# Filler matmuls at three idle spots of the TensorE stream, and the gate arithmetic moved from a prologue into early rounds of the attention loop

A Trainium2 kernel in raw Bass, reviewed for correctness before it was run.

## The reference

~~~python
import numpy as np
import jax
import jax.numpy as jnp
def _softmax(x, axis=-1):
    return jax.nn.softmax(x, axis=axis)
def _gelu(x):
    return jax.nn.gelu(x, approximate=True)
def _silu(x):
    return jax.nn.silu(x)
def _sigmoid(x):
    return jax.nn.sigmoid(x)
def _layernorm(x, axis=-1, eps=1e-05):
    m = jnp.mean(x, axis=axis, keepdims=True)
    v = jnp.var(x, axis=axis, keepdims=True)
    return (x - m) / jnp.sqrt(v + eps)
def _scatter_add(tgt, idx, src, axis=0):
    return tgt.at[idx].add(src)
def _segment_sum(src, seg, n):
    return jax.ops.segment_sum(src, seg, n)
kernel_name = 'mk_adaln_d1_jaxref_r4_1a3681'
def setup_inputs(seed: int=0):
    np.random.seed(seed)
    _w = jnp.asarray
    def _L0_attn_setup():
        import jax, jax.numpy as jnp
        import numpy as np
        DIM = 256
        NUM_HEADS = 16
        DIM_HEAD = DIM // NUM_HEADS
        NORM = DIM_HEAD ** (-0.5)
        key = jax.random.key(seed)
        k0, k1, k2, k3 = jax.random.split(key, 4)
        B, N = (2, 512)
        x = jax.random.normal(k0, (B, N, DIM), dtype=jnp.float32)
        Wq = jax.random.normal(k1, (NUM_HEADS, DIM_HEAD, DIM_HEAD), dtype=jnp.float32) * DIM_HEAD ** (-0.5)
        Wp = jax.random.normal(k2, (DIM, DIM), dtype=jnp.float32) * DIM ** (-0.5)
        bp = jax.random.normal(k3, (DIM,), dtype=jnp.float32) * 0.01
        return {'x': x, 'Wq': Wq, 'Wp': Wp, 'bp': bp}
    _L0_attn_in = _L0_attn_setup()
    def _L0_ffn_setup():
        import jax, jax.numpy as jnp
        import numpy as np
        B, S, H, F, G = (8, 512, 256, 1024, 128)
        EPS = 1e-05
        def _dequant(q, scales, g):
            K, N = q.shape
            w = (q.astype(jnp.float32) - 128.0).reshape(K // g, g, N) * scales[:, None, :]
            return w.reshape(K, N)
        key = jax.random.key(seed)
        ks = jax.random.split(key, 8)
        x = jax.random.normal(ks[0], (B, S, H), dtype=jnp.float32)
        ln_gamma = jnp.ones((H,), jnp.float32)
        ln_beta = jnp.zeros((H,), jnp.float32)
        fc1_q = jax.random.randint(ks[1], (H, F), 0, 64, dtype=jnp.int32)
        fc2_q = jax.random.randint(ks[2], (F, H), 0, 64, dtype=jnp.int32)
        fc1_scales = jax.random.uniform(ks[3], (H // G, F), jnp.float32) * 0.02 + 0.001
        fc2_scales = jax.random.uniform(ks[4], (F // G, H), jnp.float32) * 0.02 + 0.001
        fc1_bias = jax.random.normal(ks[5], (F,), jnp.float32) * 0.02
        fc2_bias = jax.random.normal(ks[6], (H,), jnp.float32) * 0.02
        return {'x': x, 'ln_gamma': ln_gamma, 'ln_beta': ln_beta, 'fc1_q': fc1_q, 'fc1_scales': fc1_scales, 'fc1_bias': fc1_bias, 'fc2_q': fc2_q, 'fc2_scales': fc2_scales, 'fc2_bias': fc2_bias}
    _L0_ffn_in = _L0_ffn_setup()
    _L0_c = _w((lambda *s: np.random.randn(*s).astype(np.float32) * 0.05)(1, 256))
    _L0_wmod = _w((lambda *s: np.random.randn(*s).astype(np.float32) * 0.05)(256, 6 * 256) * 256 ** (-0.5))
    _d = {'L0_attn_x': _L0_attn_in['x'], 'L0_attn_Wq': _L0_attn_in['Wq'], 'L0_attn_Wp': _L0_attn_in['Wp'], 'L0_attn_bp': _L0_attn_in['bp'], 'L0_ffn_ln_gamma': _L0_ffn_in['ln_gamma'], 'L0_ffn_ln_beta': _L0_ffn_in['ln_beta'], 'L0_ffn_fc1_q': _L0_ffn_in['fc1_q'], 'L0_ffn_fc1_scales': _L0_ffn_in['fc1_scales'], 'L0_ffn_fc1_bias': _L0_ffn_in['fc1_bias'], 'L0_ffn_fc2_q': _L0_ffn_in['fc2_q'], 'L0_ffn_fc2_scales': _L0_ffn_in['fc2_scales'], 'L0_ffn_fc2_bias': _L0_ffn_in['fc2_bias'], 'L0_c': _L0_c, 'L0_wmod': _L0_wmod}
    _x0 = _d['L0_attn_x']
    _d['L0_attn_x'] = jax.random.normal(jax.random.fold_in(jax.random.key(seed), 1), (1, 4096, 256), dtype=_x0.dtype)
    del _x0
    return _d
def reference(L0_attn_x, L0_attn_Wq, L0_attn_Wp, L0_attn_bp, L0_ffn_ln_gamma, L0_ffn_ln_beta, L0_ffn_fc1_q, L0_ffn_fc1_scales, L0_ffn_fc1_bias, L0_ffn_fc2_q, L0_ffn_fc2_scales, L0_ffn_fc2_bias, L0_c, L0_wmod):
    def _L0_attn_ref(x, Wq, Wp, bp):
        import jax, jax.numpy as jnp
        import numpy as np
        DIM = 256
        NUM_HEADS = 16
        DIM_HEAD = DIM // NUM_HEADS
        NORM = DIM_HEAD ** (-0.5)
        B, N, D = x.shape
        xh = x.reshape(B, N, NUM_HEADS, DIM_HEAD)
        q = jnp.einsum('bnhd,hed->bnhe', xh, Wq)
        scores = jnp.einsum('bnhe,bmhe->bhnm', q, q)
        scores = scores / NORM
        attn = jax.nn.softmax(scores, axis=-1)
        res = jnp.einsum('bhnm,bmhe->bnhe', attn, q)
        y = res.reshape(B, N, D)
        y = y @ Wp.T + bp
        return y
    def _L0_ffn_ref(x, ln_gamma, ln_beta, fc1_q, fc1_scales, fc1_bias, fc2_q, fc2_scales, fc2_bias):
        import jax, jax.numpy as jnp
        import numpy as np
        B, S, H, F, G = (8, 512, 256, 1024, 128)
        EPS = 1e-05
        def _dequant(q, scales, g):
            K, N = q.shape
            w = (q.astype(jnp.float32) - 128.0).reshape(K // g, g, N) * scales[:, None, :]
            return w.reshape(K, N)
        residual = x
        mu = jnp.mean(x, axis=-1, keepdims=True)
        var = jnp.mean(jnp.square(x - mu), axis=-1, keepdims=True)
        h = (x - mu) * jax.lax.rsqrt(var + EPS) * ln_gamma + ln_beta
        hf = h.reshape(-1, H)
        w1 = _dequant(fc1_q, fc1_scales, G)
        y = hf @ w1 + fc1_bias
        y = jax.nn.silu(y)
        w2 = _dequant(fc2_q, fc2_scales, G)
        z = y @ w2 + fc2_bias
        return residual + 0.5 * z.reshape(residual.shape)
    x = L0_attn_x
    mod = (_silu(L0_c) @ L0_wmod).reshape(L0_c.shape[0], 6, 1, -1)
    sa, ca, ga, sb, cb, gb = (mod[:, 0], mod[:, 1], mod[:, 2], mod[:, 3], mod[:, 4], mod[:, 5])
    ga = (2 * (ga >= 0) - 1) * jnp.maximum(jnp.abs(ga), 0.25)
    gb = (2 * (gb >= 0) - 1) * jnp.maximum(jnp.abs(gb), 0.25)
    h = _layernorm(x, axis=-1) * (1 + ca) + sa
    x = x + ga * _L0_attn_ref(h, L0_attn_Wq, L0_attn_Wp, L0_attn_bp)
    h = _layernorm(x, axis=-1) * (1 + cb) + sb
    x = x + gb * _L0_ffn_ref(h, L0_ffn_ln_gamma, L0_ffn_ln_beta, L0_ffn_fc1_q, L0_ffn_fc1_scales, L0_ffn_fc1_bias, L0_ffn_fc2_q, L0_ffn_fc2_scales, L0_ffn_fc2_bias)
    return x
_drawn_inputs = setup_inputs
def setup_inputs(seed=0):
    import zlib
    import numpy as np
    out = dict(_drawn_inputs(seed))
    spreads = {'L0_ffn_ln_gamma': (1.0, 0.2), 'L0_ffn_ln_beta': (0.0, 0.1)}
    factors = {'L0_attn_bp': 50.467, 'L0_ffn_fc1_bias': 64.0, 'L0_ffn_fc2_bias': 64.0}
    for name, (base, spread) in spreads.items():
        noise = np.random.default_rng([zlib.crc32(name.encode()), seed]).standard_normal(out[name].shape)
        drawn = base * np.exp(spread * noise) if base else spread * noise
        out[name] = jnp.asarray(drawn.astype(out[name].dtype))
    for name, factor in factors.items():
        out[name] = (out[name] * factor).astype(out[name].dtype)
    return out
~~~

## The kernel before

This version passed the check below.

Parts that the change does not touch are left out, as marked.

~~~python
from contextlib import ExitStack
import concourse.bass as bass
from concourse import mybir
F32, F16, BF16, I32 = mybir.dt.float32, mybir.dt.float16, mybir.dt.bfloat16, mybir.dt.int32
ALU = mybir.AluOpType
ACT = mybir.ActivationFunctionType
AX = mybir.AxisListType
P = 128
BANK = 512
N, D = 4096, 256
H, E = 16, 16
F = 1024
EPS = 1e-5
TILES = N // P
HALF = N // 2
DC = D // P
FT = F // P
GT = BANK // P
G = N // BANK
E1 = E + 1
KEEP = E - 2
KAPPA_BITS = 13
KAPPA = float(1 << KAPPA_BITS)
REACH = 120.0
Q_HEADS = 4
Q_GROUPS = H // Q_HEADS
GROUPS = G * Q_GROUPS
STEPS = TILES // 2
PAIRS = STEPS * Q_HEADS
S_RING, P_RING, K_RING = 3, 12, 4
K_STEPS = STEPS // 4
K_PAIRS = K_STEPS * Q_HEADS
FILL_K, FILL_Q, FILL_SHIFT = 16 * 8, 16 * 8, 16 * 2
RSQRT_STEPS = 12
SIZES = [3] * 21 + [1]
ENDS = [sum(SIZES[:r + 1]) for r in range(len(SIZES))]
STARTS = [0] + ENDS[:-1]
UNITS = [0, 0] + [2 - r % 2 for r in range(2, len(SIZES))]
WEIGHED = [sum(UNITS[:r + 1]) for r in range(len(SIZES))]
PLACE_ROUND = range(1, len(SIZES), 2)
SLOTS = len(PLACE_ROUND)
TURN_ATT, PROJECT, TURN_Z2, UP, DOWN = 0, 2, 10, 12, 28
ROUNDS = len(SIZES)
P_ROUNDS = P_RING // S_RING
# ... lines 45 to 57 left out
EXPS, COPIES = exp_order()
# ... lines 59 to 63 left out
    return gg * PAIRS + STARTS[r] + i if i < SIZES[r] else pair_in(gg, r - 1, i)
def seat(gg, r, i):
    at, gone = ROUNDS * gg + r, None
    for back in range(at - P_ROUNDS, -1, -P_ROUNDS):
        g, q = divmod(back, ROUNDS)
        if i < SIZES[q]:
            gone = g * PAIRS + STARTS[q] + i
            break
    return S_RING * (at % P_ROUNDS) + i, gone
class Scope:
    def __init__(self, ctx, nc, stage):
        self.nc, self.stage, self.stack = nc, stage, ctx.enter_context(ExitStack())
    def take(self, name, words):
        return self.stack.enter_context(self.nc.sbuf_tensor(f"{self.stage}_{name}", [P, words], F32))[:, :]
    def banks(self, name, n):
        return self.stack.enter_context(self.nc.psum_tensor(f"{self.stage}_{name}", [P, n, BANK], F32))[:, :, :]
    def close(self):
        self.stack.close()
def wait(eng, semaphore, value):
    if value > 0:
        eng.wait_ge(semaphore, value)
def rsqrt_guess(dve, y, v, work, step, n):
    shifted, v_eps = work[:, 0, :], work[:, 2, :]
    k = n * RSQRT_STEPS
    dve.tensor_scalar(v_eps, v, EPS, None, ALU.add).then_inc(step, 1)
    dve.wait_ge(step, k + 1)
    dve.tensor_scalar(shifted.bitcast(I32), v_eps.bitcast(I32), 1, None, ALU.logical_shift_right).then_inc(step, 1)
    dve.wait_ge(step, k + 2)
    dve.tensor_scalar(y.bitcast(I32), shifted.bitcast(I32), -1.0, float(0x5F3759DF), ALU.mult, ALU.add).then_inc(step, 1)
def rsqrt_steps(dve, y, work, step, n, steps):
    square, v_eps = work[:, 1, :], work[:, 2, :]
    k = n * RSQRT_STEPS
    for i in steps:
        dve.wait_ge(step, k + (3 + 3 * i))
        dve.tensor_tensor(square, y, y, ALU.mult).then_inc(step, 1)
        dve.wait_ge(step, k + (4 + 3 * i))
        dve.scalar_tensor_tensor(out=square, in0=square, scalar=-0.5, in1=v_eps, op0=ALU.mult, op1=ALU.mult).then_inc(step, 1)
        dve.wait_ge(step, k + (5 + 3 * i))
        dve.scalar_tensor_tensor(out=y, in0=square, scalar=1.5, in1=y, op0=ALU.add, op1=ALU.mult).then_inc(step, 1)
def rsqrt(dve, y, v, work, step, n):
    rsqrt_guess(dve, y, v, work, step, n)
    rsqrt_steps(dve, y, work, step, n, range(3))
    dve.wait_ge(step, (n + 1) * RSQRT_STEPS)
def adaln_layer(nc, x, wq_t, wp_t, bp, gamma, beta, fc1_q, fc1_s, fc1_b, fc2_q, fc2_s, fc2_b,
                c_in, wmod, eye, out):
    ctx = ExitStack()
    def sb(name, shape, dt=F32):
        return ctx.enter_context(nc.sbuf_tensor(name, shape, dt))
    def sem(name):
        return ctx.enter_context(nc.semaphore(name))
    with ctx:
        parts_dram = nc.dram_tensor("parts_dram", [2, D, N], F16, kind="Internal").ap()
        shift_dram = nc.dram_tensor("shift_dram", [2, H, N], F16, kind="Internal").ap()
# ... lines 117 to 233 left out
        FILL_MAX = 16 * 6
        def load_fall(eng, head, slot):
            rows = bass.ds(head * E, E)
            def put(stack, first, parts, src):
                dst = stack[first * E:(first + parts) * E, bass.ds(slot, 1), :].rearrange("s a n -> s (a n)")
                eng.dma_start(dst, src).then_inc(max_stacks, 16)
            def part(s, times):
                return parts_dram[s:s + 1, rows, :].broadcast_to([times, E, N])
            put(fall_k, 0, 2, part(0, 2))
# ... lines 243 to 247 left out
        with nc.Block() as block:
# ... lines 249 to 300 left out
            def _(act):
                wmod_v = wmod.rearrange("(k p) m -> p k m", p=P)
                act.dma_start(ident[:, :], eye).then_inc(const_in, 16)
                act.dma_start(wmod_sb[:, :, 0:2 * D], wmod_v[:, :, 0:2 * D]).then_inc(mod_in[0], 16)
                act.wait_ge(c_loaded, 16)
# ... lines 306 to 333 left out
                for i in range(2):
                    act.wait_ge(mod_mm, i + 1)
                    act.activation(mod[:, 2 * i:2 * i + 2, :], ps_qf[:, i, :].rearrange("p (s d) -> p s d", s=2), ACT.Copy).then_inc(mod_copied, 1)
                act.wait_ge(shift_split, 1)
                first_shifts(act, 1)
                act.activation(silu_c[:, 2, :], silu_c[:, 0, :], ACT.Exp)
            @block.tensor
            def _(pe):
# ... lines 342 to 355 left out
                    last.then_inc(z_turned, 1)
                def norms(g):
                    pe.wait_ge(sq_ready, g + 1)
                    q, b = g % 4, g // 4
                    for k in range(DC):
                        last = pe.matmul(ps_norm[32 * q:32 * q + 32, b, :], by_head[:, k, :], squares[:, k, :],
                                         start=(k == 0), stop=(k == DC - 1))
                    last.then_inc(norm_mm, 1)
                turn(0)
                pe.wait_ge(bound_step, 4)
                pe.wait_ge(diag_ready, 1)
                for k in range(DC):
                    last = pe.matmul(ps_bound[:, k * P:(k + 1) * P], bound_wide[:, k, :], wq_abs[:, k, :], start=True, stop=True)
                last.then_inc(bound_mm, 1)
                pe.wait_ge(head_step, 3)
                for g in range(G):
                    pe.wait_ge(h_ready, g + 1)
                    wait(pe, part_lo, g)
                    for k in range(DC):
                        last = pe.matmul(ps_qf[:, k, :], wq_diag[:, k, :], h_feat[:, g % 2, k, :], start=True, stop=True)
                    last.then_inc(q_feat_mm, 1)
                    if g + 1 < G:
                        turn(g + 1)
                    if g:
                        norms(g - 1)
                    pe.wait_ge(gains_ready, 1) if g == 0 else pe.wait_ge(v_copied, g)
                    for t in range(GT):
                        for k in range(DC):
                            col = (t % 2) * D + k * P
                            last = pe.matmul(ps_qt[:, t // 2, col:col + P], h_feat[:, g % 2, k, t * P:(t + 1) * P], wq_diag[:, k, :],
                                             start=True, stop=True)
                    last.then_inc(q_tok_mm, 1)
                norms(G - 1)
                pe.wait_ge(top_step, 3)
                pe.transpose(ps_row, top, ident[:, :]).then_inc(top_turned, 1)
                pe.wait_ge(top_step, 4)
                for q in range(4):
                    last = pe.matmul(ps_top[32 * q:32 * q + 32, :], top_row[0:1, :], ones[0:1, 0:1], start=True, stop=True)
                last.then_inc(top_bc, 1)
                pe.wait_ge(mod_in[1], 16)
                pe.wait_ge(wide_ready, 1)
                pe.wait_ge(part_lo, G)
                for i in range(2):
                    for k in range(DC):
                        last = pe.matmul(ps_qf[:, i, :], silu_wide[:, k, :], wmod_sb[:, k, (i + 1) * BANK:(i + 2) * BANK],
                                         start=(k == 0), stop=(k == DC - 1))
                    last.then_inc(mod_mm, 1)
                pe.wait_ge(fits_ready, 1)
                with pe.If(pe.value_load(fits[0:1, 0:1], min_val=0, max_val=1) == 0):
                    pe.wait_ge(mod_copied, 2)
                    with pe.Fori(0, H) as h:
                        with pe.Fori(0, TILES) as t:
                            pe.wait_ge(max_stacks, (h + 1) * FILL_MAX)
                            for half in range(2):
                                pe.wait_ge(half_free[half], h * TILES + (t + 1))
                                for j in range(4 * half, 4 * half + 4):
                                    last = pe.matmul(ps_half[half][:, j % 4, :],
                                                     fall_k[0:64, bass.ds(h % 2, 1), bass.ds(t * P, P)].rearrange("p a n -> p (a n)"),
                                                     fall_q[0:64, bass.ds(h % 2, 1), j * BANK:(j + 1) * BANK].rearrange("p a n -> p (a n)"),
                                                     start=True, stop=True)
                                last.then_inc(row_scores, 1)
                    pe.wait_ge(head_max, H + 1)
                    for tile in range(TILES):
                        g, t = divmod(tile, GT)
                        last = pe.matmul(ps_norm[32 * (g % 4):32 * (g % 4) + H, g // 4, t * P:(t + 1) * P],
                                         row_max[:, tile, :], ident[:, :], start=True, stop=True)
                    last.then_inc(max_turned, 1)
            @block.vector
            def _(dve):
# ... lines 425 to 448 left out
                def half_tops(b):
                    dve.wait_ge(norm_mm, 4 * b + 4)
                    dve.tensor_reduce(half_top[:, b:b + 1], ps_norm[:, b, :], AX.X, ALU.max).then_inc(top_step, 1)
                dve.memset(kappa[0:2, :], -KAPPA).then_inc(kappa_set, 1)
                dve.memset(head_of, 0.0).then_inc(head_step, 1)
                dve.wait_ge(c_exp, 1)
                dve.tensor_scalar(silu_c[:, 2, :], silu_c[:, 1, :], 1.0, None, ALU.add).then_inc(c_step, 1)
                dve.wait_ge(c_step, 2)
                dve.reciprocal(silu_c[:, 1, :], silu_c[:, 2, :]).then_inc(c_step, 1)
# ... lines 458 to 460 left out
                dve.wait_ge(const_in, 16)
                dve.tensor_reduce(in_head, ident[:, :].rearrange("p (h e) -> p h e", e=E), AX.X, ALU.add).then_inc(head_ready, 1)
                stats_of(0)
                stats_of(1)
# ... lines 465 to 467 left out
                dve.tensor_copy(mod_col[:, 0:2], ps_col[:, 0:2]).then_inc(col_ready, 1)
                dve.tensor_scalar(mod_col[:, 2:4], ps_col[:, 2:4], 1.0, None, ALU.add).then_inc(col_ready, 1)
                dve.wait_ge(wq_in, 16)
                dve.wait_ge(head_ready, 1)
# ... lines 472 to 474 left out
                dve.wait_ge(diag_ready, 1)
                dve.scalar_tensor_tensor(out=wq_abs, in0=wq_diag, scalar=-1.0, in1=wq_diag, op0=ALU.mult, op1=ALU.max).then_inc(bound_step, 1)
                dve.wait_ge(col_ready, 2)
                dve.scalar_tensor_tensor(out=bound[:, 0, :], in0=mod_col[:, 2:4], scalar=-1.0, in1=mod_col[:, 2:4], op0=ALU.mult, op1=ALU.max)
                dve.scalar_tensor_tensor(out=bound[:, 1, :], in0=mod_col[:, 0:2], scalar=-1.0, in1=mod_col[:, 0:2],
                                         op0=ALU.mult, op1=ALU.max).then_inc(bound_step, 1)
                dve.wait_ge(bound_step, 2)
                dve.scalar_tensor_tensor(out=bound[:, 1, :], in0=bound[:, 0, :], scalar=16.0, in1=bound[:, 1, :],
                                         op0=ALU.mult, op1=ALU.add).then_inc(bound_step, 1)
                dve.wait_ge(bound_step, 3)
                for k in range(DC):
# ... lines 486 to 494 left out
                dve.wait_ge(bound_mm, 1)
                dve.tensor_reduce(most, ps_bound, AX.X, ALU.max).then_inc(gain_step, 1)
                dve.wait_ge(gain_step, 1)
                dve.tensor_scalar(most, most, 2.0 ** -40, 2.0 ** 60, ALU.max, ALU.min).then_inc(gain_step, 1)
                dve.wait_ge(gain_step, 2)
                dve.tensor_scalar(gain_bits[:, 2:3], most.bitcast(I32), 23, None, ALU.logical_shift_right).then_inc(gain_step, 1)
                dve.wait_ge(gain_step, 3)
                dve.tensor_scalar(gain_bits[:, 0:1], gain_bits[:, 2:3], -1.0, 265.0, ALU.mult, ALU.add)
                dve.tensor_scalar(gain_bits[:, 1:2], gain_bits[:, 2:3], 2.0, -147.0, ALU.mult, ALU.add).then_inc(gain_step, 1)
                dve.wait_ge(gain_step, 4)
                dve.tensor_scalar(gains[:, 0:2].bitcast(I32), gain_bits[:, 0:2], 23, None, ALU.logical_shift_left).then_inc(gains_ready, 1)
                dve.wait_ge(gains_ready, 1)
                stats_of(2)
# ... lines 508 to 525 left out
                dve.wait_ge(top_step, 2)
                dve.tensor_tensor(top, half_top[:, 0:1], half_top[:, 1:2], ALU.max).then_inc(top_step, 1)
                dve.wait_ge(top_turned, 1)
                dve.tensor_reduce(top_row[0:1, :], ps_row.rearrange("p (q h) -> p h q", q=4), AX.X, ALU.max).then_inc(top_step, 1)
                dve.wait_ge(top_step, 4)
                dve.tensor_reduce(peak[0:1, :], top_row[0:1, :], AX.X, ALU.max).then_inc(top_step, 1)
                dve.wait_ge(top_bc, 1)
                dve.tensor_scalar(top_scale, ps_top, 0.25 / (KAPPA * KAPPA), None, ALU.mult).then_inc(scale_ready, 1)
                dve.wait_ge(top_step, 5)
                dve.tensor_scalar(fits[0:1, :], peak[0:1, :], exp_scale[0:1, :], 4.0 * REACH, ALU.mult, ALU.is_le).then_inc(fits_ready, 1)
                dve.wait_ge(fits_ready, 1)
                in_reach = dve.value_load(fits[0:1, 0:1], min_val=0, max_val=1)
                with dve.If(in_reach == 0):
                    for half in range(2):
                        dve.memset(half_max[:, :, half:half + 1], 0.0).then_inc(half_free[half], 1)
                    with dve.Fori(0, H) as h:
                        with dve.Fori(0, TILES) as t:
                            for half in range(2):
                                dve.wait_ge(row_scores, h * (2 * TILES) + t * 2 + (half + 1))
                                dve.tensor_reduce(half_max[:, bass.ds(t, 1), half:half + 1], ps_half[half],
                                                  AX.XY, ALU.max).then_inc(half_free[half], 1)
                        for half in range(2):
                            dve.wait_ge(half_free[half], h * TILES + (TILES + 1))
                        dve.tensor_reduce(row_max[:, :, bass.ds(h, 1)], half_max, AX.X, ALU.max).then_inc(head_max, 1)
                        dve.wait_ge(head_max, h + 1)
                    dve.tensor_scalar(row_max, row_max, 2.0, None, ALU.mult).then_inc(head_max, 1)
                    dve.wait_ge(root_done, 2)
                    dve.memset(root, 0.0).then_inc(head_max, 1)
                    dve.wait_ge(max_turned, 1)
                    dve.wait_ge(head_max, H + 2)
                for b in range(2):
                    dve.wait_ge(root_done, b + 1)
                    dve.scalar_tensor_tensor(out=shift[:, b, :], in0=ps_norm[:, b, :], scalar=0.5 / KAPPA, in1=root[:, b, :],
                                             op0=ALU.mult, op1=ALU.add).then_inc(shift_ready, 1)
                    dve.wait_ge(shift_ready, b + 1)
                    dve.tensor_copy(shift_parts[:, 0, b, :], shift[:, b, :]).then_inc(hi_ready, 1)
# ... lines 562 to 606 left out
        with nc.Block() as block:
# ... lines 608 to 652 left out
            def _(act):
# ... lines 654 to 664 left out
                for gg in range(GROUPS):
                    c, group = divmod(gg, Q_GROUPS)
                    for r in range(ROUNDS):
# ... lines 668 to 670 left out
                        place_free(act, gg, r, both - 1)
                        act.activation(place(gg, r, 0, both), ps_scores[:, 0:2 * both, :], ACT.Exp, scale=scale).then_inc(exps_done, 1)
                        if c > 0 and (group, r) in tanh_in:
                            tanh(c - 1, tanh_in[group, r])
# ... lines 675 to 677 left out
                for half in range(2):
# ... lines 679 to 683 left out
                    for f in range(FT):
                        act.wait_ge(tail_up, FT * half + f + 1)
                        act.activation(hidden[:, f, cols], ps_scores[:, f % 4, 0:D], ACT.Silu, bias=b1_col[:, f:f + 1]).then_inc(tail_hidden, 1)
            @block.tensor
            def _(pe):
# ... lines 689 to 710 left out
                def weigh(gg, unit):
                    j, b = divmod(unit, 2)
                    if unit == 0:
                        pe.wait_ge(sums_cleared, 1) if gg == 0 else pe.wait_ge(group_done, gg)
                    if b == 0:
                        pe.wait_ge(exps_done, max(EXPS[gg * PAIRS + Q_HEADS * j + hq] for hq in range(Q_HEADS)))
                    for hq in range(Q_HEADS):
                        r = next(r for r in range(ROUNDS) if Q_HEADS * j + hq < ENDS[r])
# ... lines 719 to 722 left out
                def by_columns(to, held, moved, start, stop):
                    for q in range(4):
                        last = pe.matmul(to[32 * q:32 * q + 32, :], held[:, 32 * q:32 * q + 32], moved, start=start, stop=stop)
                    return last
                def turn(bank, source):
                    for t in range(GT):
                        for q in range(4):
# ... lines 730 to 732 left out
                def turn_sums(gg):
                    pe.wait_ge(sums_copied, gg + 1)
                    turn(ps_sums, lambda t: sums_sb[:, t * P:(t + 1) * P]).then_inc(sums_turned, 1)
                def turn_att(o, k, bank):
                    turn(bank, lambda t: att[:, t, k * P:(k + 1) * P]).then_inc(att_turned, 1)
                def project(t, to):
                    for k in range(DC):
                        last = by_columns(to, att_feat[:, k, t * P:(t + 1) * P], wp[:, k, :], k == 0, k == DC - 1)
                    last.then_inc(proj_mm, 1)
                def turn_z2(k, bank):
                    turn(bank, lambda t: z2[:, t, k * P:(k + 1) * P]).then_inc(z2_turned, 1)
                def up(f, k, bank):
                    last = by_columns(bank, w1[:, k, f * P:(f + 1) * P], ffn_in[:, k, :], k == 0, k == DC - 1)
                    if k == DC - 1:
# ... lines 747 to 751 left out
                def out_piece(o, s):
# ... lines 753 to 769 left out
                    elif TURN_Z2 <= s < TURN_Z2 + DC:
                        k = s - TURN_Z2
                        pe.wait_ge(z2_ready, o + 1) if k == 0 else pe.wait_ge(fi_ready, 2 * o + 1)
                        turn_z2(k, ps_out)
                    elif UP <= s < UP + DC * FT:
# ... lines 775 to 795 left out
                            scores(gg, r, i)
                        if r == 0 and gg > 0:
                            for unit in range(WEIGHED[-1], 2 * STEPS):
                                weigh(gg - 1, unit)
                        if r == 1 and gg > 0:
                            turn_sums(gg - 1)
                        for unit in range(WEIGHED[r] - UNITS[r], WEIGHED[r]):
                            weigh(gg, unit)
                        if r in PLACE_ROUND and c > 0:
                            out_piece(c - 1, group * SLOTS + r // 2)
                for unit in range(WEIGHED[-1], 2 * STEPS):
                    weigh(GROUPS - 1, unit)
                turn_sums(GROUPS - 1)
                o = G - 1
                pe.wait_ge(group_done, GROUPS)
                for k in range(DC):
                    turn_att(o, k, ps_scores[:, k, :])
                for t in range(GT):
                    if t == 0:
                        pe.wait_ge(af_ready, 2 * o + 2)
                    project(t, [ps_scores[:, 2, :], ps_out][t // 2][:, (t % 2) * D:(t % 2 + 1) * D])
                for half in range(2):
                    cols = slice(half * D, (half + 1) * D)
                    pe.wait_ge(z2_ready, o + half + 1)
                    wait(pe, tail_in, DC * half)
                    for k in range(DC):
                        for t in range(2):
                            last = by_columns(ps_scores[:, 4, k * D + t * P:k * D + (t + 1) * P],
                                              z2[:, 2 * half + t, k * P:(k + 1) * P], ident[:, :], True, True)
                    last.then_inc(tail_turned, 1)
                    pe.wait_ge(tail_in, DC * (half + 1))
                    for f in range(FT):
                        wait(pe, tail_hidden, FT * half + f - 3)
                        for k in range(DC):
                            last = by_columns(ps_scores[:, f % 4, 0:D], w1[:, k, f * P:(f + 1) * P], ffn_in[:, k, cols],
                                              k == 0, k == DC - 1)
                        last.then_inc(tail_up, 1)
                    for t in range(2):
                        for f in range(FT):
                            if t == 0:
                                pe.wait_ge(tail_hidden, FT * half + f + 1)
                            last = by_columns([ps_scores[:, 5, :], ps_out][half][:, t * D:(t + 1) * D],
                                              hidden[:, f, (2 * half + t) * P:(2 * half + t + 1) * P], w2[:, f, :],
# ... lines 839 to 841 left out
            def _(dve):
# ... lines 843 to 845 left out
                def divide(gg):
# ... lines 847 to 854 left out
                    dve.tensor_tensor(att[:, :, cols].rearrange("p t (h e) -> p t h e", h=Q_HEADS), turned[:, :, :, 0:E],
                                      inverse.unsqueeze(3).broadcast_to([P, GT, Q_HEADS, E]), ALU.mult).then_inc(group_done, 1)
                def take_att(o, k, bank):
                    dve.wait_ge(att_turned, 2 * o + k + 1)
                    dve.tensor_copy(att_feat[:, k, :], bank).then_inc(af_ready, 1)
                def residual(o, b, bank):
                    dve.wait_ge(proj_mm, GT * o + 2 * b + 2)
                    if b == 0:
                        dve.wait_ge(xb_ready, o + 1)
                        wait(dve, base_step, 3 * o)
                    dve.tensor_tensor(x1[:, 2 * b:2 * b + 2, :], bank.rearrange("p (t d) -> p t d", d=D),
                                      x_now[:, 2 * b:2 * b + 2, :], ALU.add).then_inc(x1_ready, 1)
                def copy_scores(gg, r):
                    n = gg * PAIRS + STARTS[r] + 2
                    dve.wait_ge(scores_ready, n + 1)
                    place_free(dve, gg, r, 2)
                    dve.tensor_copy(place(gg, r, 2), ps_scores[:, 4:6, :]).then_inc(copied, 1)
                def add_bias(o):
                    dve.wait_ge(xn_in, 16 * (o + 1))
                    dve.tensor_tensor(x_now, x_now, wide(bp_ga[:, :]), ALU.add).then_inc(xb_ready, 1)
                def base_of(o, i):
                    if i == 0:
                        wait(dve, y_stored, 32 * o)
                        if o == 0:
                            dve.wait_ge(shift_stored, 16 * 8)
                        dve.tensor_tensor(base, hid, wide(mod[:, 3, :]), ALU.mult).then_inc(base_step, 1)
                    else:
                        dve.wait_ge(base_step, 3 * o + i)
                        dve.tensor_tensor(base, base, [wide(b2_gb[:, :]), x1][i - 1], ALU.add).then_inc(base_step, 1)
                def bn_stats(src, tiles, done=False):
                    for t in tiles:
# ... lines 886 to 917 left out
                def norms(o, r):
# ... lines 919 to 939 left out
                    elif r == 20:
                        second_norm(o)
                def take_z2(o, k, bank):
                    dve.wait_ge(z2_turned, 2 * o + k + 1)
                    dve.tensor_scalar(ffn_in[:, k, :], bank, gamma_col[:, k:k + 1], beta_col[:, k:k + 1],
                                      ALU.mult, ALU.add).then_inc(fi_ready, 1)
                def take_up(o, f):
                    dve.wait_ge(up_mm, FT * o + f + 1)
                    dve.tensor_scalar(half_in[:, f % 2, :], ps_out, b1_col[:, f:f + 1], 0.5, ALU.add, ALU.mult).then_inc(half_ready, 1)
                def finish_hidden(o, f):
                    dve.wait_ge(tanh_done, FT * o + f + 1)
                    dve.scalar_tensor_tensor(out=hidden[:, f, :], in0=half_tanh[:, f % 2, :], scalar=1.0, in1=half_in[:, f % 2, :],
                                             op0=ALU.add, op1=ALU.mult).then_inc(hidden_ready, 1)
                def finish_y(o, b, bank):
                    dve.wait_ge(down_mm, GT * o + 2 * b + 2)
                    dve.wait_ge(base_step, 3 * o + 3)
                    dve.tensor_tensor(base[:, 2 * b:2 * b + 2, :], bank.rearrange("p (t d) -> p t d", d=D),
                                      base[:, 2 * b:2 * b + 2, :], ALU.add).then_inc(y_ready, 1)
                def after_piece(o, s):
                    if TURN_ATT <= s < TURN_ATT + DC:
                        take_att(o, s - TURN_ATT, ps_out)
                    elif s in (PROJECT + 1, PROJECT + 3):
                        b = (s - PROJECT) // 2
                        residual(o, b, ps_out)
                    elif TURN_Z2 <= s < TURN_Z2 + DC:
                        take_z2(o, s - TURN_Z2, ps_out)
                    elif UP <= s < UP + DC * FT and (s - UP) % DC == DC - 1:
                        take_up(o, (s - UP) // DC)
                    elif s in (DOWN + FT - 1, DOWN + 2 * FT - 1):
                        finish_y(o, (s - DOWN) // FT, ps_out)
                def after_tanh(o, s):
                    if UP <= s < UP + DC * FT and (s - UP) % DC == DC - 1:
                        finish_hidden(o, (s - UP) // DC)
                dve.memset(ps_sums, 0.0).then_inc(sums_cleared, 1)
                dve.wait_ge(mod_copied, 2)
                gates = mod[:, 0:4:3, :]
                dve.tensor_scalar(sign, gates, 0.0, 2.0, ALU.is_ge, ALU.mult).then_inc(mod_step, 1)
                dve.tensor_scalar(negated, gates, -1.0, None, ALU.mult).then_inc(mod_step, 1)
                dve.wait_ge(mod_step, 2)
                dve.tensor_scalar(sign, sign, -1.0, None, ALU.add).then_inc(mod_step, 1)
                dve.tensor_tensor(negated, negated, gates, ALU.max).then_inc(mod_step, 1)
                dve.wait_ge(mod_step, 4)
                dve.scalar_tensor_tensor(out=gates, in0=negated, scalar=0.25, in1=sign, op0=ALU.max, op1=ALU.mult).then_inc(mod_step, 1)
                dve.tensor_scalar(mod[:, 2, :], mod[:, 2, :], 1.0, None, ALU.add).then_inc(mod_step, 1)
                dve.wait_ge(mod_step, 6)
                dve.tensor_scalar(sign[:, 0, :], mod[:, 3, :], 0.5, None, ALU.mult).then_inc(mod_step, 1)
                dve.wait_ge(mod_step, 7)
                def weights(part):
                    if part == 0:
                        dve.wait_ge(weights_in, 160)
                        dve.tensor_tensor(bp_ga[:, :], bp_ga[:, :], mod[:, 0, :], ALU.mult).then_inc(w_step, 1)
                        dve.tensor_tensor(b2_gb[:, :], b2_gb[:, :], sign[:, 0, :], ALU.mult).then_inc(w_step, 1)
                    elif part == 1:
                        for k in range(DC):
                            dve.tensor_tensor(wp[:, k, :], wp[:, k, :], mod[:, 0, :], ALU.mult).then_inc(w_step, 1)
                    elif part in (2, 3):
                        k = part - 2
                        dve.scalar_tensor_tensor(out=w1[:, k, :], in0=w1_int[:, k, :], scalar=-128.0, in1=w1_scale[:, k, :],
                                                 op0=ALU.add, op1=ALU.mult).then_inc(w_step, 1)
                    elif part in (4, 5):
                        rows = slice((part - 4) * FT // 2, (part - 3) * FT // 2)
                        dve.scalar_tensor_tensor(out=w2[:, rows, :], in0=w2_int[:, rows, :], scalar=-128.0, in1=w2_scale[:, rows, :],
                                                 op0=ALU.add, op1=ALU.mult).then_inc(w_step, 1)
                    else:
                        dve.wait_ge(w_step, [8, 12][part - 6])
                        for k in range((part - 6) * FT // 2, (part - 5) * FT // 2):
                            dve.tensor_tensor(w2[:, k, :], w2[:, k, :], sign[:, 0, :], ALU.mult).then_inc(w_step, 1)
                for gg in range(GROUPS):
                    c, group = divmod(gg, Q_GROUPS)
                    for r in range(ROUNDS):
                        if SIZES[r] == 3:
                            copy_scores(gg, r)
                        if r == 0 and gg > 0:
                            copy_sums(gg - 1)
                        if r == 1 and gg > 0:
                            divide(gg - 1)
                        if c > 0:
                            if r - 2 in PLACE_ROUND:
                                after_tanh(c - 1, group * SLOTS + PLACE_ROUND.index(r - 2))
                            elif r == 1 and group > 0:
                                after_tanh(c - 1, group * SLOTS - 1)
                            if r in PLACE_ROUND:
                                after_piece(c - 1, group * SLOTS + PLACE_ROUND.index(r))
                            if group == 0:
                                norms(c - 1, r)
                            if group == 2 and r in (14, 16, 18):
                                base_of(c - 1, (r - 14) // 2)
                        if gg == 1 and 4 <= r < 12:
                            weights(r - 4)
                        if (group, r) == (3, 12):
                            add_bias(c)
                copy_sums(GROUPS - 1)
                divide(GROUPS - 1)
                o = G - 1
                for k in range(DC):
                    take_att(o, k, ps_scores[:, k, :])
                def wide2(v):
                    return v.unsqueeze(1).broadcast_to([P, 2, D])
                def stats_of_half(src, half, r):
                    n = 2 * o + 2 * half + r
                    tiles = range(2 * half, 2 * half + 2)
                    for t in tiles:
                        last = dve.bn_stats(st2[:, t, :], src[:, t, :])
                    last.then_inc(n_stats, 1)
                    dve.wait_ge(n_stats, n + 1)
                    for t in tiles:
                        last = dve.bn_aggr(mo2[:, r, t, :], st2[:, t, :])
                    last.then_inc(n_mom, 1)
                    dve.wait_ge(n_mom, n + 1)
# ... lines 1049 to 1056 left out
                for half in range(2):
# ... lines 1058 to 1062 left out
                    dve.wait_ge(z1_ready, half + 1)
                    dve.tensor_tensor(hid[:, pair, :], z1[:, pair, :], wide2(mod[:, 2, :]), ALU.mult).then_inc(scaled, 1)
                    dve.wait_ge(scaled, 2 * o + half + 1)
                    dve.tensor_tensor(hid[:, pair, :], hid[:, pair, :], wide2(mod[:, 1, :]), ALU.add).then_inc(hid_ready, 1)
                    dve.wait_ge(hid_ready, 2 * o + half + 1)
                    stats_of_half(hid, half, 1)
                    scaled_half(z2, hid, half, 1).then_inc(z2_ready, 1)
                dve.wait_ge(y_stored, 32 * o)
                for half in range(2):
                    pair = slice(2 * half, 2 * half + 2)
                    dve.tensor_tensor(base[:, pair, :], hid[:, pair, :], wide2(mod[:, 3, :]), ALU.mult).then_inc(tail_base, 1)
                    dve.wait_ge(tail_base, 3 * half + 1)
                    dve.tensor_tensor(base[:, pair, :], base[:, pair, :], wide2(b2_gb[:, :]), ALU.add).then_inc(tail_base, 1)
                    dve.wait_ge(tail_base, 3 * half + 2)
                    dve.tensor_tensor(base[:, pair, :], base[:, pair, :], x1[:, pair, :], ALU.add).then_inc(tail_base, 1)
                    dve.wait_ge(tail_base, 3 * half + 3)
                    dve.wait_ge(tail_down, half + 1)
                    dve.tensor_tensor(base[:, pair, :], [ps_scores[:, 5, :], ps_out][half].rearrange("p (t d) -> p t d", d=D),
                                      base[:, pair, :], ALU.add).then_inc(y_ready, 1)
_INS = ['L0_attn_x', 'L0_attn_Wq', 'L0_attn_Wp', 'L0_attn_bp', 'L0_ffn_ln_gamma', 'L0_ffn_ln_beta', 'L0_ffn_fc1_q',
        'L0_ffn_fc1_scales', 'L0_ffn_fc1_bias', 'L0_ffn_fc2_q', 'L0_ffn_fc2_scales', 'L0_ffn_fc2_bias', 'L0_c', 'L0_wmod']
def kernel(**inputs):
# ... lines 1085 to 1094 left out
    args = [nc.dram_tensor(name, a.shape, mybir.dt.from_np(a.dtype), kind="ExternalInput").ap() for name, a in arrays.items()]
    out = nc.dram_tensor("out", (1, N, D), F32, kind="ExternalOutput").ap()
# ... lines 1097 to 1100 left out
~~~

## The change

TensorE idles at three points: before a turn in the first block, while the fit test is worked out, and before the tail's feed-forward. The new `keep_running` issues identity-by-identity matmuls there into scratch PSUM columns, so that the array's clock stays released for the real matmuls that follow. The gate arithmetic on `mod` is also cut into four parts and run in rounds 4 to 7 of group 0. VectorE can then start copying scores at once instead of finishing the gates first.

~~~diff
--- before.py
+++ after.py
@@ -81,8 +81,11 @@
         self.stack.close()
 def wait(eng, semaphore, value):
     if value > 0:
         eng.wait_ge(semaphore, value)
+def keep_running(pe, bank, operand, times):
+    for _ in range(times):
+        pe.matmul(bank, operand, operand, start=True, stop=True)
 def rsqrt_guess(dve, y, v, work, step, n):
     shifted, v_eps = work[:, 0, :], work[:, 2, :]
     k = n * RSQRT_STEPS
     dve.tensor_scalar(v_eps, v, EPS, None, ALU.add).then_inc(step, 1)
@@ -373,8 +376,10 @@
                     wait(pe, part_lo, g)
                     for k in range(DC):
                         last = pe.matmul(ps_qf[:, k, :], wq_diag[:, k, :], h_feat[:, g % 2, k, :], start=True, stop=True)
                     last.then_inc(q_feat_mm, 1)
+                    if g == 2:
+                        keep_running(pe, ps_turn[:, 0, 0:P], ident[:, :], 22)
                     if g + 1 < G:
                         turn(g + 1)
                     if g:
                         norms(g - 1)
@@ -399,8 +404,9 @@
                     for k in range(DC):
                         last = pe.matmul(ps_qf[:, i, :], silu_wide[:, k, :], wmod_sb[:, k, (i + 1) * BANK:(i + 2) * BANK],
                                          start=(k == 0), stop=(k == DC - 1))
                     last.then_inc(mod_mm, 1)
+                keep_running(pe, ps_qf[:, 0, 0:P], ident[:, :], 14)
                 pe.wait_ge(fits_ready, 1)
                 with pe.If(pe.value_load(fits[0:1, 0:1], min_val=0, max_val=1) == 0):
                     pe.wait_ge(mod_copied, 2)
                     with pe.Fori(0, H) as h:
@@ -813,8 +819,9 @@
                 for t in range(GT):
                     if t == 0:
                         pe.wait_ge(af_ready, 2 * o + 2)
                     project(t, [ps_scores[:, 2, :], ps_out][t // 2][:, (t % 2) * D:(t % 2 + 1) * D])
+                keep_running(pe, ps_scores[:, 3, 0:P], ident[:, :], 40)
                 for half in range(2):
                     cols = slice(half * D, (half + 1) * D)
                     pe.wait_ge(z2_ready, o + half + 1)
                     wait(pe, tail_in, DC * half)
@@ -970,21 +977,26 @@
                 def after_tanh(o, s):
                     if UP <= s < UP + DC * FT and (s - UP) % DC == DC - 1:
                         finish_hidden(o, (s - UP) // DC)
                 dve.memset(ps_sums, 0.0).then_inc(sums_cleared, 1)
-                dve.wait_ge(mod_copied, 2)
                 gates = mod[:, 0:4:3, :]
-                dve.tensor_scalar(sign, gates, 0.0, 2.0, ALU.is_ge, ALU.mult).then_inc(mod_step, 1)
-                dve.tensor_scalar(negated, gates, -1.0, None, ALU.mult).then_inc(mod_step, 1)
-                dve.wait_ge(mod_step, 2)
-                dve.tensor_scalar(sign, sign, -1.0, None, ALU.add).then_inc(mod_step, 1)
-                dve.tensor_tensor(negated, negated, gates, ALU.max).then_inc(mod_step, 1)
-                dve.wait_ge(mod_step, 4)
-                dve.scalar_tensor_tensor(out=gates, in0=negated, scalar=0.25, in1=sign, op0=ALU.max, op1=ALU.mult).then_inc(mod_step, 1)
-                dve.tensor_scalar(mod[:, 2, :], mod[:, 2, :], 1.0, None, ALU.add).then_inc(mod_step, 1)
-                dve.wait_ge(mod_step, 6)
-                dve.tensor_scalar(sign[:, 0, :], mod[:, 3, :], 0.5, None, ALU.mult).then_inc(mod_step, 1)
-                dve.wait_ge(mod_step, 7)
+                def modulation(part):
+                    if part == 0:
+                        dve.wait_ge(mod_copied, 2)
+                        dve.tensor_scalar(sign, gates, 0.0, 2.0, ALU.is_ge, ALU.mult).then_inc(mod_step, 1)
+                        dve.tensor_scalar(negated, gates, -1.0, None, ALU.mult).then_inc(mod_step, 1)
+                    elif part == 1:
+                        dve.wait_ge(mod_step, 2)
+                        dve.tensor_scalar(sign, sign, -1.0, None, ALU.add).then_inc(mod_step, 1)
+                        dve.tensor_tensor(negated, negated, gates, ALU.max).then_inc(mod_step, 1)
+                    elif part == 2:
+                        dve.wait_ge(mod_step, 4)
+                        dve.scalar_tensor_tensor(out=gates, in0=negated, scalar=0.25, in1=sign, op0=ALU.max, op1=ALU.mult).then_inc(mod_step, 1)
+                        dve.tensor_scalar(mod[:, 2, :], mod[:, 2, :], 1.0, None, ALU.add).then_inc(mod_step, 1)
+                    else:
+                        dve.wait_ge(mod_step, 6)
+                        dve.tensor_scalar(sign[:, 0, :], mod[:, 3, :], 0.5, None, ALU.mult).then_inc(mod_step, 1)
+                        dve.wait_ge(mod_step, 7)
                 def weights(part):
                     if part == 0:
                         dve.wait_ge(weights_in, 160)
                         dve.tensor_tensor(bp_ga[:, :], bp_ga[:, :], mod[:, 0, :], ALU.mult).then_inc(w_step, 1)
@@ -1023,8 +1035,10 @@
                             if group == 0:
                                 norms(c - 1, r)
                             if group == 2 and r in (14, 16, 18):
                                 base_of(c - 1, (r - 14) // 2)
+                        if gg == 0 and 4 <= r < 8:
+                            modulation(r - 4)
                         if gg == 1 and 4 <= r < 12:
                             weights(r - 4)
                         if (group, r) == (3, 12):
                             add_bias(c)
~~~

## The check

The check is the build for the chip, then a run in the instruction-level simulator with its race detector on. The run must end, and the outputs must be finite and agree with the reference within bounds. The ways it can end:

A. it passes
B. a data race: two accesses to the same memory (SBUF, PSUM or DRAM) that nothing orders, a PSUM bank conflict among them
C. a semaphore race: a wait that different increments can meet, or an increment or clear that is not ordered with a wait and can change what the wait sees
D. deadlock or hang: instructions wait on each other for ever, whether the build finds the cycle, the simulator stops, or the run times out
E. NaN or inf turns up in an output or on the way
F. wrong values: finite, but they differ from the reference by more than the check allows
G. a read of memory that was never written or still holds another tile's data, or an access out of bounds
H. the build refuses the kernel: no space, an operand or instruction that the hardware rules do not allow, or a check of the builder such as low-precision accumulation
I. the chip stops the program with an error

## The review, before the run

**Filler in `ps_qf` (least trusted).** The code just above the filler computes the modulation rows. For `i` in 0, 1 it writes `ps_qf[:, i, :]` and then does `last.then_inc(mod_mm, 1)`. ScalarE is the reader: `act.wait_ge(mod_mm, i + 1)`, then `act.activation(mod[:, 2 * i:2 * i + 2, :], ps_qf[:, i, :]..., ACT.Copy).then_inc(mod_copied, 1)`.

The new line `keep_running(pe, ps_qf[:, 0, 0:P], ident[:, :], 14)` follows the loop directly. It overwrites columns 0 to 127 of bank 0, all 128 partitions, with `start=True`.

The order runs one way only. `mod_mm` holds ScalarE until the product is ready, but nothing holds TensorE until ScalarE has read it. TensorE's last waits before the filler are `mod_in[1]`, `wide_ready` and `part_lo` at G. All three come before the modulation matmuls, and `part_lo` covers only the earlier use of `ps_qf`. `fits_ready` is waited for after the filler.

The release semaphore exists: `pe.wait_ge(mod_copied, 2)`. It stands only inside the `If` for the fallback, after the filler. `mod_copied >= 1` before the filler would have sufficed, since only bank 0 is written.

By time, `mod_mm` reaches 1 after the first pair of matmuls. ScalarE then has only the second pair, two 512-column matmuls, in which to start and finish a 512-column PSUM read. It has other work queued in front of that copy. If the copy is late, `mod[:, 0, 0:128]`, the first half of `ga`, becomes rows of the identity. If it is on time the values are right, but the accesses are still unordered. The Trainium skill's page "PSUM — Partial Sum Buffer" also says that two engines on one bank and quadrant at once is an error, not a stall.

**Filler in `ps_turn` at `g == 2`.** `turn(2)` filled it, and its readers produce `h_feat`. TensorE has already passed `pe.wait_ge(h_ready, 3)` and used both halves of that `h_feat`, so the bank-0 read is over. `turn(3)` then overwrites it on the same engine, and the z_turned increment comes only after that. Safe as far as the shown lines go.

**Filler in `ps_scores[:, 3, 0:P]`.** The last foreign reader of bank 3 is the Exp of round 20 in the last group, since round 21 has one pair and uses banks 0 and 1. The `weigh` calls waited on `exps_done` for every pair. `turn_att` uses banks 0 and 1; `project` uses bank 2 and `ps_out`. The later `up` for f = 3 rewrites bank 3 on TensorE before `tail_up` lets ScalarE read it. Safe.

**Filler operands.** `ident` is [128, 128], already loaded and used earlier by TensorE. The output is 128 fp32 columns in one bank. Each matmul is a closed group with no other group open in its bank. There are no semaphore increments, so no count shifts.

**Moved gates.** Rounds 4, 5, 6 and 7 exist in group 0, because ROUNDS is 22. The increments are 2, 2, 2 and 1, which matches the waits at 2, 4, 6 and 7. The four parts run in order on one queue.

The first shown user of the gated rows is `weights(0)` at gg = 1, round 4. `add_bias(0)` is at gg = 3, and `norms` and `base_of` need c > 0. All are later on VectorE. `mod_copied` reaches 2 in the first block, so part 0 cannot hang. `gates` is only a view, so defining it early reads nothing.

**Numerics.** The gate arithmetic is unchanged, and filler results are never meant to be read.

The fault found is the write of `ps_qf` bank 0 against ScalarE's copy. A detector that works from semaphore order reports it whatever the timing. Wrong values follow only if detection depends on a late copy.

A 4%, B 89%, C 1%, D 1%, E 1%, F 2%, G 1%, H 1%, I 0%

Forecast: B

## The result

The version failed with a data race.

~~~text
PsumBankConflict: PSUM bank conflict (core 0): Activation READ(start_ps) and the earlier PE WRITE(start_ps) both use PSUM bank 2, partitions 0-31, and nothing orders them: the earlier instruction is PE instruction #209 and engine Activation is only synchronized with PE instructions through #199. Two engines may not access one 2048-byte PSUM bank within the same 32-partition quadrant at the same time, reads included and whether or not their bytes overlap (here partitions 0-127 on PE and 0-127 on Activation): the bank is one single-ported RAM per partition and the hardware does not arbitrate. On trn2 the NEFF runs to completion and NRT reports TRAINIUM_NC_ERROR_TYPE_PSUM_COLLISION (NRT_EXEC_COMPLETED_WITH_ERR, code 1004), a colliding read can return corrupted data and a colliding Activation or DVE write is mostly dropped; measured for every pairing of a PE write, an Activation read or write and a DVE read or write in one block, clean across quadrants and across banks. Order the two with a semaphore wait, or put them on different banks. (neuron-cc's scheduler fences such pairs, in a pass concourse does not run; Tile serializes the accesses to each PSUM bank.)
Prior Instruction I-628 :  PE Matmult out=[dt.float32@start_ps_set+1024:[[4096, 128], [1, 128]]] in=[dt.float32@ident_set:[[128, 128], [1, 128]], dt.float32@ident_set:[[128, 128], [1, 128]]] start_tensor_calc=True stop_tensor_calc=True tile_size=(128, 128) tile_position=(0, 0) 
Current Instruction I-354 : ACT Activation wait:S[mod_mm]>=1 out=[dt.float32@mod_set:[[1024, 128], [1, 512]]] in=[dt.float32@start_ps_set+1024:[[4096, 128], [1, 512]], 0, 1, 0] func=ActivationFunctionType.Copy  update:S[mod_copied]++1
~~~

## The repair

A later version passed the same check. Against the failing version:

~~~diff
--- before.py
+++ after.py
@@ -399,19 +399,20 @@
                 last.then_inc(top_bc, 1)
                 pe.wait_ge(mod_in[1], 16)
                 pe.wait_ge(wide_ready, 1)
                 pe.wait_ge(part_lo, G)
                 for i in range(2):
                     for k in range(DC):
                         last = pe.matmul(ps_qf[:, i, :], silu_wide[:, k, :], wmod_sb[:, k, (i + 1) * BANK:(i + 2) * BANK],
                                          start=(k == 0), stop=(k == DC - 1))
                     last.then_inc(mod_mm, 1)
-                keep_running(pe, ps_qf[:, 0, 0:P], ident[:, :], 14)
+                pe.wait_ge(v_copied, G)
+                keep_running(pe, ps_qt[:, 0, 0:P], ident[:, :], 14)
                 pe.wait_ge(fits_ready, 1)
                 with pe.If(pe.value_load(fits[0:1, 0:1], min_val=0, max_val=1) == 0):
                     pe.wait_ge(mod_copied, 2)
                     with pe.Fori(0, H) as h:
                         with pe.Fori(0, TILES) as t:
                             pe.wait_ge(max_stacks, (h + 1) * FILL_MAX)
                             for half in range(2):
                                 pe.wait_ge(half_free[half], h * TILES + (t + 1))
                                 for j in range(4 * half, 4 * half + 4):
~~~

## Why

The fault is `keep_running(pe, ps_qf[:, 0, 0:P], ident[:, :], 14)`, placed directly after the loop that computes the modulation rows. That loop writes `ps_qf[:, i, :]` for `i` in 0 and 1, and each trip ends with `last.then_inc(mod_mm, 1)`.

ScalarE reads the result with `act.wait_ge(mod_mm, i + 1)` and an `ACT.Copy` of `ps_qf[:, i, :]` into `mod`, which increments `mod_copied`. So `mod_mm` makes the read follow the product. Nothing makes the next TensorE write into the same bank follow the read.

The last waits on TensorE before the filler are `mod_in[1]`, `wide_ready` and `part_lo` at `G`. All three stand before the modulation matmuls. `pe.wait_ge(fits_ready, 1)` comes after the filler, and `pe.wait_ge(mod_copied, 2)` comes later still, inside the fallback `If`. Before the change no later TensorE write to `ps_qf` appears in the lines printed of this block for the path that skips the `If`, so no release was needed there.

The message names this pair:

- The prior instruction is a PE matmult with `ident` as both operands, 128 columns wide, at `start_ps_set+1024`. An offset of 1024 fp32 values is two banks of 512, hence "PSUM bank 2", which is `ps_qf[:, 0, :]`.
- The current instruction is the Activation Copy of 512 columns from the same offset, with `wait:S[mod_mm]>=1`. That is the `i = 0` copy.
- ScalarE "is only synchronized with PE instructions through #199", while the write is #209.

The numbers fit if each matmul counts as one instruction. Then #199 is the second matmul of trip `i = 0`, #200 and #201 are trip `i = 1`, and the fillers are #202 to #215. The named write would be the eighth filler. The message does not state its numbering rule, so this is only consistent with it.

The report calls the PE write the earlier access. Whether `mod` held identity rows in that run is not shown, because the conflict is what was reported.

**The repair.** Two lines act together.

- `keep_running(pe, ps_qt[:, 0, 0:P], ident[:, :], 14)` takes the filler out of the bank that ScalarE still has to read. This removes the reported pair. It is a cure, since the shared bank is gone and not merely an ordering that the detector cannot see.
- `pe.wait_ge(v_copied, G)` makes the new target safe. In the group loop TensorE already uses `pe.wait_ge(v_copied, g)` before it rewrites `ps_qt` for each `g` from 1. That makes `v_copied` the release of `ps_qt`, and the value `G` covers the last group. Without the wait the filler could meet the readers of the last group's `ps_qt`. That variant was not run, and the lines that increment `v_copied` are left out.

A smaller change would keep `ps_qf` and put `pe.wait_ge(mod_copied, 1)` before the filler. This was not run. It would hold TensorE idle until the copy is done, in the very gap that the filler is meant to cover.

The other two fillers and the moved gate arithmetic are unchanged by the repair. They are in the version that passed, so they did not cause this failure.

The evidence does not settle why this filler and not the first one is named.

## On a chip

Yes, harm is possible: the Trainium skill's page "PSUM — Partial Sum Buffer" says the hardware does not arbitrate two engines on one bank and quadrant, that the run then ends with error 1004, and that colliding reads mostly get wrong data. The code adds a second harm without any overlap: a filler that finishes before the copy leaves identity rows in the first 128 columns of `ga`. Whether a given chip run hits either depends on timing, which no run above shows.

## The review in hindsight

The review was right about the place and the letter. The deciding step was "The order runs one way only": it set `mod_mm` against the missing reverse wait, and then found `mod_copied` only "inside the `If` for the fallback, after the filler". The tool named the same pair, the filler write and the `i = 0` copy.

One sentence had no support in the printed code: "It has other work queued in front of that copy." The ScalarE lines just before the copy are left out, so what was queued there could not be known. The forecast did not need it, because the accesses are unordered however early the copy starts.

The closing of the other two fillers and of the moved gates agrees with the later version, which keeps them and passes.

## What to carry to other kernels

When a change adds a write to a scratch area, look for the wait that holds the writer until the last reader is done; a producer's semaphore orders only the read after the write. In PSUM compare whole banks per quadrant, not columns: a dummy matmul whose result nobody wants still occupies its bank. If the filler is moved to another bank, carry that bank's own release semaphore along, at the count that covers the bank's last reader before the filler, as the repair does with `v_copied` at `G`.
